# A change to a kernel

A Trainium2 kernel in Tile for eight cores. Each change is traced through the code before it is run; then its result is given, and at the end why.

## The inputs

From the reference program:

~~~python
kernel_name = 'mk_decoder_preln_d1_seqx_r4_683c66'
~~~

The reference program's inputs, by name, type and shape, before any split over the cores:

~~~text
x: bfloat16 [32, 128, 256]
ctx_1024: bfloat16 [32, 128, 256]
L0_attn_Wq: bfloat16 [256, 256]
L0_attn_bq: bfloat16 [256]
L0_attn_Wk: bfloat16 [256, 256]
L0_attn_bk: bfloat16 [256]
L0_attn_Wv: bfloat16 [256, 256]
L0_attn_bv: bfloat16 [256]
L0_attn_Wo: bfloat16 [256, 256]
L0_attn_bo: bfloat16 [256]
L0_xattn_Wq: bfloat16 [256, 256]
L0_xattn_Wk: bfloat16 [256, 256]
L0_xattn_Wv: bfloat16 [256, 256]
L0_ffn_w1_w: bfloat16 [1024, 256]
L0_ffn_w1_s: bfloat16 [1024]
L0_ffn_w2_w: bfloat16 [1024, 256]
L0_ffn_w2_s: bfloat16 [1024]
L0_ffn_h1_w: bfloat16 [1024, 1024]
L0_ffn_h1_s: bfloat16 [1024]
L0_ffn_h2_w: bfloat16 [1024, 1024]
L0_ffn_h2_s: bfloat16 [1024]
L0_ffn_w3_w: bfloat16 [256, 1024]
L0_ffn_w3_s: bfloat16 [256]
~~~

## The kernel

This version passes the check below. Parts that the changes do not touch are left out, as marked.

~~~python
from contextlib import ExitStack
from concourse import mybir
F32 = mybir.dt.float32
BF16 = mybir.dt.bfloat16
ACT = mybir.ActivationFunctionType
ALU = mybir.AluOpType
AX = mybir.AxisListType
ENG = mybir.EngineType
GROUPS = [list(range(8))]
EIGHT = ("core_a", "core_b", "hbm")
NB = 4
def input_shard_spec():
    rows = (EIGHT, None)
    vec = (EIGHT,)
    return {
# ... lines 16 to 19 left out
        "L0_ffn_h1_w": rows,
        "L0_ffn_h2_w": rows,
        "L0_ffn_w3_w": rows,
        "L0_ffn_w1_s": vec,
        "L0_ffn_w2_s": vec,
        "L0_ffn_h1_s": vec,
# ... lines 26 to 45 stand in the diff
        self.rels, self.slot, self.t = 0, None, None
# ... lines 47 to 138 stand in the diff
                    cost += 108
                rows = o.rows
# ... lines 141 to 172 stand in the diff
        for d in o.deps:
            if d.eng != o.eng:
                t = max(t, d.end + (0 if d.eng == "X" else 350 if d.eng == "WIRE" or o.eng == "WIRE" else 190))
            elif o.eng not in ("PE", "WIRE"):
                t = max(t, d.end + 125)
        return t
def kernel(tc, ins, outs):
# ... lines 180 to 183 left out
    def idle(slot, n):
        t = pp.tile([128, 512], F32, name="idle", tag=f"p{slot}", bufs=1)
        for _ in range(n):
            pe.matmul(t[:, 0:128], lhsT=zeros["w"][:], rhs=zeros["w"][:], start=True, stop=True)
    plan = Plan(idle)
    op = plan.op
    with ExitStack() as stack:
# ... lines 191 to 198 left out
        class Buf:
            def __init__(self, shape, dtype, name, bufs):
                self.args = (shape, dtype, name, bufs)
                self.t = None
            def __getitem__(self, k):
                if self.t is None:
                    shape, dtype, name, bufs = self.args
# ... lines 206 to 213 left out
        bias = single([128, 3, 256], BF16, "bias")
# ... lines 215 to 223 left out
        x_bf = single([128, NB, 256], BF16, "x_bf")
        ctx_bf = single([128, NB, 256], BF16, "ctx_bf")
        wnat, nat, came = {}, {}, {}
# ... lines 227 to 243 left out
        bo = single([128, 256], BF16, "bo")
# ... lines 245 to 251 left out
        bv = single([128, 256], BF16, "bv")
# ... lines 253 to 268 left out
        v1 = [single([128, 16, 17], BF16, f"v1_{b}") for b in range(NB)]
        v2 = [single([128, 16, 17], BF16, f"v2_{b}") for b in range(NB)]
        negm = [single([128, 4, 32], BF16, f"negm{i}") for i in range(2 * NB)]
        def mk_band():
# ... lines 273 to 275 left out
        def mk_par():
            dve.tensor_reduce(out=par[:], in_=band[:].rearrange("p j a d -> p a j d"), axis=AX.XY, op=ALU.add)
            dve.tensor_scalar(out=parq[:], in0=par[:], scalar1=0.25, scalar2=None, op0=ALU.mult)
        def mk_causal():
# ... lines 280 to 282 left out
        def mk_ones():
            for t in v1 + v2:
                pool.memset(t[:, :, 16:17], 1.0)
        def mk_sel(j):
            def f():
                if j == 0:
                    pool.memset(esel[:], 0.0)
                pool.affine_select(out=esel[:], in_=esel[:], compare_op=ALU.not_equal, fill=1.0,
                                   base=-32 * j, pattern=[[-1, 4], [0, 128]], channel_multiplier=1)
            return f
        def mk_negm():
# ... lines 294 to 325 stand in the diff
        h1a = single([128, 8, 8, 128], BF16, "h1_all")
        h2m = single([128, 8, 128], BF16, "h2_mine")
        h2a = single([128, 8, 8, 128], BF16, "h2_all")
        w3m = single([128, 8, 32], BF16, "w3_mine")
        w3a = single([128, 8, 8, 32], BF16, "w3_all")
        y = single([128, NB, 256], BF16, "y")
# ... lines 332 to 339 left out
        link, landed = {}, []
        def open_link():
            link["cc"] = stack.enter_context(
                tc.collective(replica_groups=GROUPS, shared_outs=[d for d, _ in shared], sems=len(shared)))
        def send(i):
            cc = link["cc"]
# ... lines 346 to 353 stand in the diff
                if extra is None:
# ... lines 355 to 366 stand in the diff
                        for kb in range(2):
                            c = (w * 2 + kb) * 128
# ... lines 369 to 392 stand in the diff
            rs = Buf([128, 1], F32, "rs", 4)
            xn = Buf([128, 256], BF16, "xn", 4)
            def stats():
                dve.bn_stats(out=st[:], in_=src)
            def aggr():
                dve.bn_aggr(out=mv[:], in_=st[:])
            def eps():
                dve.tensor_scalar(out=ve[:], in0=mv[:, 1:2], scalar1=1e-5, scalar2=None, op0=ALU.add)
            def rstd():
                pool.tensor_tensor(out=rs[:], in0=ve[:], in1=halfneg[:], op=ALU.pow)
# ... lines 403 to 421 stand in the diff
                          start=(kb == 0), stop=(kb == 1 and bi is None))
            if bi is not None:
                pe.matmul(ps[:, 0:256], lhsT=ones[:], rhs=bias[:, bi, :], start=False, stop=True)
        def chan_major(ps, col, xT, w, bi=None):
            for mb in range(2):
                dst = ps[:, col + mb * 128 : col + mb * 128 + 128]
                for kb in range(2):
                    pe.matmul(dst, lhsT=w(kb, mb), rhs=xT[:, kb, :],
                              start=(kb == 0), stop=(kb == 1 and bi is None))
                if bi is not None:
                    pe.matmul(dst, lhsT=bias[:, bi, mb * 128 : mb * 128 + 128], rhs=ones[:], start=False, stop=True)
        def plain(n):
# ... lines 434 to 441 stand in the diff
                chan_major(bk, 0, cT, plain("xattn_Wk"))
            def even():
                (dve.tensor_scalar_mul if ("kT", b) in ON_DVE else act.mul)(flat(kT[:, b, 0]), bk[:, 0:256], 0.25)
            def odd():
                if ("kT1", b) in ON_DVE:
                    dve.tensor_scalar(out=flat(kT[:, b, 1]), in0=bk[:, 0:256], scalar1=parq[:, 1:2], scalar2=None, op0=ALU.mult)
                else:
                    act.mul(out=flat(kT[:, b, 1]), in_=bk[:, 0:256], mul=parq[:, 1:2])
# ... lines 450 to 463 stand in the diff
                    if first:
                        psum(o)
                    for blk in range(2):
                        for pr in range(2):
                            h, c = blk * 8 + j * 2 + pr, (blk * 2 + pr) * 128
                            pe.matmul(o[:, h * 17 : h * 17 + 17], lhsT=pts[j][:, c : c + 128],
                                      rhs=v[:, h, :], start=True, stop=True)
# ... lines 471 to 484 stand in the diff
            qm = Buf([128, 2, 128], BF16, "qm", 3)
            def mqk():
                psum(q)
                chan_major(q, 0, xT, plain("attn_Wq"), 0)
                chan_major(q, 256, xT, plain("attn_Wk"), 1)
            def mv():
                psum(sv)
                tok_major(sv, xT, "attn_Wv", 2 if V_BIAS[b] == "e" else None)
            def vadd(eng, src):
                return lambda: eng.tensor_tensor(out=v1[b][:, :, 0:16], in0=heads(src()), in1=heads(bv[:]), op=ALU.add)
            def phi():
                dve.scalar_tensor_tensor(out=flat(qk[:]), in0=e[:], scalar=1.0, in1=q[:], op0=ALU.min, op1=ALU.max)
            def odd():
                if b in ODD_ACT:
# ... lines 499 to 520 stand in the diff
                    for p in range(2):
                        for j in range(4):
                            if blk == 0 and p == 0:
                                psum(sb[j])
                            g = slice(32 * j, 32 * j + (32 if p else 16))
                            c = (blk * 2 + p) * 128
# ... lines 527 to 537 stand in the diff
                return lambda: act.copy(out=flat(pts[j][:]), in_=sb[j][:])
            def on_sbuf(j):
                return lambda: dve.tensor_tensor(out=flat(pts[j][:]), in0=flat(pts[j][:]), in1=flat(causal[:]), op=ALU.mult)
            def on_pool(j):
                return lambda: pool.affine_select(out=pts[j][:], in_=pts[j][:], compare_op=ALU.is_ge, fill=0.0,
                                                  base=0, pattern=[[0, 4], [1, 128]], channel_multiplier=-1)
            done = {}
            for how in "pds":
                for j in range(4):
# ... lines 547 to 559 stand in the diff
                def __init__(self, p):
# ... lines 561 to 568 stand in the diff
            def floor():
                dve.tensor_scalar(out=den[:], in0=hv(o)[:, :, 16:17], scalar1=1e-6, scalar2=None, op0=ALU.add)
            def inv():
                dve.reciprocal(out=rec[:], in_=den[:])
# ... lines 573 to 605 stand in the diff
                    for p in range(2):
                        for j in range(4):
                            if blk == 0 and p == 0:
                                psum(sb[j])
                            g = slice(32 * j, 32 * j + (32 if p else 16))
# ... lines 611 to 623 stand in the diff
                    return lambda: dve.tensor_reduce(out=nm[:, j, 0:4], in_=sb[j][:].rearrange("p (s k) -> p s k", s=4),
                                                     axis=AX.X, op=ALU.max, negate=True)
                tb = Bank("mm", BF16)
                nmT = Buf([128, 128], BF16, "nmT", 3)
                def mt():
                    psum(tb)
                    pe.transpose(tb[:, 0:128], flat(nm[:]), ident[:])
                def scores():
# ... lines 632 to 638 left out
                def shift():
                    for s in range(4):
                        for j in js:
                            g = slice(32 * j, 32 * j + 32)
                            pe.matmul(ab[j][:, s * 128 : s * 128 + 128], lhsT=esel[g, s, :], rhs=nmT[g, :],
# ... lines 644 to 660 stand in the diff
                dve.reciprocal(out=rec[:], in_=hv(o)[:, :, 16:17])
            def norm():
                dve.tensor_tensor(out=heads(ao[:]), in0=hv(o)[:, :, 0:16],
                                  in1=rec[:].broadcast_to([128, 16, 16]), op=ALU.mult)
# ... lines 665 to 675 stand in the diff
            hB = single([128, 8, 128], BF16, f"hB{b}")
# ... lines 677 to 683 stand in the diff
                    psum(ps)
                    for i in range(2):
                        for w in range(2):
                            c = (w * 2 + i) * 128
                            for kb in range(2):
                                pe.matmul(ps[:, c : c + 128], lhsT=fa[:, m0 + i, w, kb, :], rhs=x3T[:, b, kb, :],
                                          start=(kb == 0), stop=(kb == 1))
                def half():
                    dve.scalar_tensor_tensor(out=flat(t[:]), in0=flat(g[:]), scalar=1.0, in1=ps[:, 0:256],
                                             op0=ALU.add, op1=ALU.mult)
                def gate():
                    dve.tensor_tensor(out=flat(hA[:, m0 : m0 + 2, :]), in0=ps[:, 256:512], in1=flat(t[:]), op=ALU.mult)
                def up():
# ... lines 697 to 711 stand in the diff
                    def mm(k0, ps=ps, m0=m0):
                        def fn():
                            if k0 == 0:
                                psum(ps)
                            for i in range(4):
                                for kb in (k0, k0 + 1):
                                    pe.matmul(ps[:, i * 128 : i * 128 + 128], lhsT=wa[:, m0 + i, kb, :], rhs=src[:, kb, :],
                                              start=(kb == 0 and i == 0), stop=(kb == 7 and i == 3))
                        return fn
                    def gelu(ps=ps, m0=m0):
# ... lines 722 to 734 stand in the diff
                    def fn():
                        if k0 == 0:
                            psum(ps)
                        for kb in range(k0, k1):
                            pe.matmul(ps[:, 0 : c1 - c0], lhsT=hC[:, kb, :], rhs=w3a[:, c0 // 32 : c1 // 32, kb, :],
                                      start=(kb == 0), stop=(kb == 7))
                    return fn
                def add(ps=ps, c0=c0, c1=c1):
                    dve.tensor_tensor(out=y[:, b, c0:c1], in0=ps[:, 0 : c1 - c0], in1=x2[:, b, c0:c1], op=ALU.add)
                def give(i=i, c0=c0, c1=c1):
                    send(4 + b + i)
# ... lines 746 to 756 stand in the diff
        prep("attn_Wo", "Wo")
        prep("xattn_Wk", "xWk")
        prep("xattn_Wv", "xWv")
        prep("xattn_Wq", "xWq")
# ... lines 761 to 763 left out
        for b in range(NB):
            kr, vr = ctx_side(b)
            x3.append(attn2(b, attn1(b), kr, vr))
# ... lines 767 to 771 stand in the diff
~~~

## The check

Each version is built for the chip and then run in the instruction-level simulator with its race detector on. The run must end, and the outputs must be finite and agree with the reference within bounds. A version can fail by a data race, a semaphore race, a deadlock, NaN or inf, wrong values, a read of memory that it has not written, or a refusal by the build. The simulator fills memory that was never written with NaN and refuses most reads of bytes that still belong to an earlier tile. Tile gives a tile its slot at its first write; tiles of one tag take their slots in the order in which the code first writes them, while other ready work may be reordered; a deadlock over slots is found when the kernel is built.

## Change 1, to the kernel above

~~~diff
--- before.py
+++ after.py
@@ -26,20 +26,42 @@
         "L0_ffn_h2_s": vec,
         "L0_ffn_w3_s": vec,
     }
-STAGGER = 12000
-SWITCH, ROWS = 3000, 0
-ORDER = {}
-for _n in ("ln1", "qk", "v1", "s1", "mask1", "pv1", "o1", "ln2", "q2", "l2", "max2", "st2", "exp2", "pv2", "ln3",
-           "ctxk", "ctxv", "silu", "h1", "h2", "w3", "fw"):
-    ORDER.update({(_n, _b): 0 for _b in range(NB)})
-ORDER.update({_n: 0 for _n in ("Wq", "Wk", "Wv", "Wo", "xWk", "xWv", "xWq")})
-ON_DVE = {"Wq"}
-MASKS = ["ddps"] * NB
-X2_POOL = set()
-GATE_POOL = set()
-V_BIAS = ["e"] * NB
-ODD_ACT = set()
+ON_DVE = {
+    ("aT", 0), ("aT", 1), ("cT", 1), ("cT", 2), ("fw", 1), ("fw", 3), ("kT", 1), ("kT1", 1), ("kT1", 2),
+    ("nmT", 0), ("nmT", 2), ("q2", 2), ("q2", 3), ("x3T", 1), ("x3T", 2), ("x3T", 3), ("xT1", 2),
+}
+MASKS = ["dspp", "dppp", "dppp", "dppp"]
+X2_POOL = {0, 1, 2}
+GATE_POOL = {(0, 0), (0, 2), (1, 0), (1, 2), (2, 0), (2, 2), (3, 0), (3, 2)}
+V_BIAS = ["e", "p", "e", "e"]
+ODD_ACT = {2, 3}
 HALVES = set()
+SEQUENCE = [
+    0, 2, 1, 3, 52, 9, 53, 12, 54, 130, 55, 10, 131, 13, 132, 14, 56, 133, 11, 209, 57, 210, 134, 58, 287, 15, 135,
+    59, 211, 288, 136, 212, 289, 290, 137, 213, 60, 8, 291, 18, 61, 138, 63, 240, 64, 62, 45, 139, 83, 46, 65, 66,
+    214, 162, 141, 140, 67, 71, 16, 69, 68, 215, 72, 25, 22, 70, 30, 142, 144, 73, 17, 145, 143, 74, 24, 75, 76,
+    148, 152, 77, 216, 150, 78, 149, 79, 146, 80, 151, 217, 40, 81, 147, 82, 23, 218, 84, 4, 19, 153, 154, 85, 155,
+    156, 219, 123, 47, 157, 86, 20, 49, 158, 222, 5, 87, 223, 48, 88, 159, 228, 89, 124, 292, 160, 293, 7, 31, 161,
+    21, 90, 163, 6, 32, 224, 91, 294, 92, 35, 225, 226, 230, 93, 33, 36, 227, 94, 164, 34, 95, 229, 37, 165, 96,
+    125, 99, 318, 50, 51, 26, 97, 38, 220, 27, 98, 295, 202, 28, 100, 221, 127, 101, 103, 102, 203, 104, 296, 204,
+    105, 41, 166, 167, 206, 107, 231, 168, 232, 233, 42, 234, 106, 235, 109, 43, 236, 108, 169, 110, 44, 111, 237,
+    297, 112, 205, 170, 113, 300, 171, 114, 301, 238, 126, 302, 172, 29, 115, 308, 207, 173, 280, 239, 303, 128,
+    116, 304, 241, 117, 306, 118, 242, 119, 208, 243, 174, 129, 307, 175, 281, 298, 120, 244, 285, 39, 305, 177,
+    299, 121, 282, 122, 245, 309, 178, 310, 311, 284, 246, 312, 363, 283, 176, 286, 358, 366, 313, 179, 364, 368,
+    361, 365, 359, 182, 314, 369, 367, 360, 372, 315, 180, 362, 247, 181, 316, 373, 370, 248, 317, 183, 371, 249,
+    319, 374, 185, 381, 320, 184, 250, 321, 382, 187, 322, 323, 383, 186, 251, 324, 375, 188, 189, 252, 253, 325,
+    384, 257, 326, 376, 385, 256, 377, 254, 378, 255, 190, 191, 379, 327, 192, 193, 258, 328, 380, 259, 260, 194,
+    329, 261, 391, 265, 195, 392, 196, 197, 393, 198, 386, 263, 199, 387, 264, 200, 394, 262, 201, 401, 395, 330,
+    331, 411, 332, 388, 334, 402, 389, 404, 403, 412, 406, 390, 405, 413, 415, 407, 414, 409, 266, 267, 408, 268,
+    416, 269, 424, 270, 410, 271, 396, 417, 272, 397, 418, 425, 273, 426, 398, 333, 427, 399, 274, 400, 419, 275,
+    428, 335, 276, 420, 336, 277, 421, 337, 422, 278, 338, 423, 279, 339, 458, 341, 444, 454, 429, 445, 430, 447,
+    446, 342, 431, 448, 340, 449, 459, 344, 462, 452, 460, 450, 345, 346, 343, 434, 451, 455, 461, 435, 453, 456,
+    436, 457, 437, 463, 438, 464, 465, 347, 467, 348, 466, 349, 432, 350, 477, 433, 351, 478, 352, 353, 439, 354,
+    440, 355, 468, 441, 356, 469, 442, 357, 443, 470, 501, 471, 492, 502, 497, 503, 493, 495, 487, 494, 498, 479,
+    496, 499, 490, 488, 480, 500, 504, 472, 481, 489, 473, 491, 474, 475, 510, 476, 511, 512, 513, 505, 514, 506,
+    507, 508, 482, 509, 483, 520, 484, 521, 485, 522, 486, 515, 516, 517, 518, 523, 519, 524, 525, 530, 526, 531,
+    527, 532, 528, 533, 529, 534,
+]
 class Bank:
     def __init__(self, kind, dtype=F32):
         self.kind, self.dtype = kind, dtype
@@ -47,92 +69,46 @@
     def __getitem__(self, k):
         return self.t[k]
 class Op:
-    def __init__(self, eng, cost, fn, deps, prio, acq, rel, table, rows):
-        self.eng, self.cost, self.fn, self.deps, self.prio = eng, cost, fn, deps, prio
+    def __init__(self, eng, cost, fn, deps, acq, rel, table, rows):
+        self.eng, self.cost, self.fn, self.deps = eng, cost, fn, deps
         self.acq, self.rel, self.table, self.rows = acq, rel, table, rows
-        self.end, self.due = None, 0
+        self.end = None
 class Plan:
     KINDS = {"mm": (0, 1, 2, 3), "f": (2, 3, 0, 1), "s": (4, 5, 6, 7)}
     def __init__(self, idle):
         self.ops = []
         self.idle = idle
-    def op(self, eng, cost, fn, deps=(), prio=0, acq=(), rel=(), table=None, rows=False):
-        o = Op(eng, cost, fn, [d for d in deps if d is not None], (prio, len(self.ops)), list(acq), list(rel), table, rows)
+    def op(self, eng, cost, fn, deps=(), acq=(), rel=(), table=None, rows=False):
+        o = Op(eng, cost, fn, [d for d in deps if d is not None], list(acq), list(rel), table, rows)
         for b in o.rel:
             b.rels += 1
         self.ops.append(o)
         return o
     def at(self, t):
-        o = Op("X", 0, None, [], (0, 0), [], [], None, False)
+        o = Op("X", 0, None, [], [], [], None, False)
         o.end = t
         return o
-    def order(self):
+    def order(self, sequence):
         free = {e: 0.0 for e in ("PE", "ACT", "DVE", "POOL", "WIRE")}
         slot_free = [0.0] * 8
         table, rows = "exp", False
         s_left = sum(1 for o in self.ops if any(b.kind == "s" for b in o.acq))
-        f_begun = False
         out = []
-        users = {}
-        for o in reversed(self.ops):
-            o.way = o.cost + 190 + max(getattr(o, "way", 0), o.due)
-            for d in o.deps:
-                d.way = max(getattr(d, "way", 0), o.way)
-        for o in self.ops:
-            o.prio = (o.prio[0] - o.way, o.prio[1])
-            o.missing = 0
-            for d in o.deps:
-                if d.eng != "X":
-                    o.missing += 1
-                    users.setdefault(id(d), []).append(o)
-        ready = [o for o in self.ops if o.missing == 0]
-        for o in ready:
-            o.after = self.after(o)
-        def slots_for(banks):
-            pick, t = [], 0.0
-            for b in banks:
-                allowed = list(self.KINDS[b.kind])
-                if b.kind == "f" and s_left == 0:
-                    allowed += self.KINDS["s"]
-                allowed = [i for i in allowed if i not in pick]
-                if not allowed:
-                    return None, None
-                i = min(allowed, key=lambda i: slot_free[i])
-                if slot_free[i] == float("inf"):
-                    return None, None
-                pick.append(i)
-                t = max(t, slot_free[i])
-            return pick, t
-        while ready:
-            best = {}
-            for o in ready:
-                t = max(free[o.eng], o.after)
-                pick = []
-                if o.acq:
-                    pick, tb = slots_for(o.acq)
-                    if pick is None:
-                        continue
-                    t = max(t, tb + 190)
-                best.setdefault(o.eng, []).append((t, o, pick))
-            choice = None
-            for e, cand in best.items():
-                t0 = min(c[0] for c in cand)
-                now = [c for c in cand if c[0] <= t0 + 60]
-                c = min(now, key=lambda c: self.rank(c[1], table, rows))
-                soon = [h for h in cand if h[1].prio < c[1].prio and t0 + 60 < h[0] < c[0] + c[1].cost - 60 and h[0] < t0 + 350]
-                if soon:
-                    h = min(soon, key=lambda h: self.rank(h[1], table, rows))
-                    c = min((x for x in now if x[0] + x[1].cost <= h[0] + 60), key=lambda x: self.rank(x[1], table, rows), default=h)
-                if choice is None or c[0] < choice[0]:
-                    choice = c
-            t, o, pick = choice
+        for i in sequence:
+            o = self.ops[i]
+            t, pick = max(free[o.eng], self.after(o)), []
+            for b in o.acq:
+                allowed = self.KINDS[b.kind] + (self.KINDS["s"] if b.kind == "f" and s_left == 0 else ())
+                pick.append(min((i for i in allowed if i not in pick), key=lambda i: slot_free[i]))
+                t = max(t, slot_free[pick[-1]] + 190)
+            assert t < float("inf"), "no bank"
             cost = o.cost
             if o.eng == "PE":
                 begun = max(free["PE"], 700)
                 n = int((t - begun - 50) / 107 if t < 5000 else (t - begun - 100) * 0.85 / 66)
                 unused = [i for i in range(8) if i not in pick and slot_free[i] <= begun]
                 if n > 0 and unused:
-                    out.append(Op("PE", 0, lambda n=n, i=unused[0]: self.idle(i, n), [], 0, [], [], None, False))
+                    out.append(lambda n=n, i=unused[0]: self.idle(i, n))
                 if t < 5000:
                     cost *= 1.62
                 if o.rows and not rows:
@@ -141,32 +117,19 @@
             if o.table and o.table != table:
                 cost += 1283
                 table = o.table
-            o.start = t
             o.end = t + cost
             free[o.eng] = o.end
             for b, i in zip(o.acq, pick):
                 b.slot, b.done = i, 0.0
                 slot_free[i] = float("inf")
-                f_begun = f_begun or b.kind == "f"
-            if any(b.kind == "s" for b in o.acq):
-                s_left -= 1
+            s_left -= any(b.kind == "s" for b in o.acq)
             for b in o.rel:
                 b.rels -= 1
                 b.done = max(b.done, o.end)
                 if b.rels == 0:
                     slot_free[b.slot] = b.done
-            ready.remove(o)
-            for u in users.get(id(o), ()):
-                u.missing -= 1
-                if u.missing == 0:
-                    u.after = self.after(u)
-                    ready.append(u)
-            out.append(o)
+            out.append(o.fn)
         return out
-    @staticmethod
-    def rank(o, table, rows):
-        late = SWITCH if o.table and o.table != table else ROWS if o.rows and not rows else 0
-        return o.prio[0] + late, o.prio[1]
     @staticmethod
     def after(o):
         t = 0.0
@@ -294,32 +257,32 @@
             for b in range(NB):
                 for t in negm[2 * b : 2 * b + (2 if b in HALVES else 1)]:
                     pool.memset(t[:], 0.0)
-        c_band = op("POOL", 1057, mk_band, prio=0)
-        c_par = op("DVE", 399, mk_par, [c_band], prio=0)
-        c_causal = op("POOL", 1165, mk_causal, prio=0)
-        c_ones = op("POOL", 568, mk_ones, [c_causal], prio=0)
-        c_sel = [op("POOL", 579 if j else 1165, mk_sel(j), [plan.at(7000)], prio=0) for j in range(4)]
-        c_negm = op("POOL", 540 + 135 * len(HALVES), mk_negm, [plan.at(7000)], prio=0)
+        c_band = op("POOL", 1057, mk_band)
+        c_par = op("DVE", 399, mk_par, [c_band])
+        c_causal = op("POOL", 1165, mk_causal)
+        c_ones = op("POOL", 568, mk_ones, [c_causal])
+        c_sel = [op("POOL", 1165, mk_sel(0), [plan.at(7000)])]
+        c_sel += [op("POOL", 579, mk_sel(j), c_sel[:]) for j in range(1, 4)]
+        c_negm = op("POOL", 540 + 135 * len(HALVES), mk_negm, [plan.at(7000)])
         wT, wready = {}, {}
-        def evac(key, prio, n, dst, src, deps, rel, half=False):
+        def evac(key, n, dst, src, deps, rel, half=False):
             if key in ON_DVE:
                 cost = (n / 1.92 if half else n / 0.96) + 66
-                return op("DVE", cost, lambda: dve.tensor_copy(out=dst(), in_=src()), deps, prio, rel=rel)
-            return op("ACT", n / 1.2 + 51, lambda: act.copy(out=dst(), in_=src()), deps, prio, rel=rel)
+                return op("DVE", cost, lambda: dve.tensor_copy(out=dst(), in_=src()), deps, rel=rel)
+            return op("ACT", n / 1.2 + 51, lambda: act.copy(out=dst(), in_=src()), deps, rel=rel)
         def flat(t):
             return t.rearrange("p a b -> p (a b)")
         def prep(n, key):
             wT[n] = single([128, 2, 256], BF16, n + "T")
             b = Bank("mm", BF16)
-            prio = ORDER[key]
             def mm():
                 psum(b)
                 for kb in range(2):
                     for mb in range(2):
                         c = kb * 256 + mb * 128
                         pe.transpose(b[:, c : c + 128], wnat[n][:, mb, kb * 128 : kb * 128 + 128], ident[:])
-            t = op("PE", 264, mm, [came[n]], prio, acq=[b])
-            wready[n] = evac(key, prio, 512, lambda: flat(wT[n][:]), lambda: b[:, 0:512], [t], [b], True)
+            t = op("PE", 264, mm, [came[n]], acq=[b])
+            wready[n] = evac(key, 512, lambda: flat(wT[n][:]), lambda: b[:, 0:512], [t], [b], True)
         fm = single([128, 2, 2, 128], BF16, "w12_mine")
         fa = single([128, 8, 2, 2, 128], BF16, "w12_all")
         h1m = single([128, 8, 128], BF16, "h1_mine")
@@ -346,8 +309,8 @@
             d, s = shared[i]
             inc = cc.remote_dma_broadcast_einops(d, s, remote_sem=cc.sems[i], repeat="R p f -> S p R f")
             cc.wait_inc(cc.sems[i], inc, acquire=[d])
-        c_link = op("POOL", 200, open_link, prio=0)
-        def scaled(n, prio, extra=None):
+        c_link = op("POOL", 200, open_link)
+        def scaled(n, extra=None):
             t, s = nat[n]
             o = single(list(t.shape), BF16, n + "sc")
             def f():
@@ -355,12 +318,11 @@
                     dve.tensor_scalar(out=o[:], in0=t[:], scalar1=s[:], scalar2=None, op0=ALU.mult)
                 else:
                     dve.tensor_scalar(out=o[:], in0=t[:], scalar1=s[:], scalar2=extra, op0=ALU.mult, op1=ALU.mult)
-            return o, op("DVE", 129 + t.shape[1] * 0.261, f, [came[n]], prio)
+            return o, op("DVE", 129 + t.shape[1] * 0.261, f, [came[n]])
         def ffn_weight(i):
             b = Bank("mm", BF16)
-            prio = ORDER["fw", i]
             if i == 0:
-                srcs = [scaled("w1", prio, 0.5), scaled("w2", prio)]
+                srcs = [scaled("w1", 0.5), scaled("w2")]
                 def mm():
                     psum(b)
                     for w, (o, _) in enumerate(srcs):
@@ -369,24 +331,24 @@
                             pe.transpose(b[:, c : c + 128], o[:, kb * 128 : kb * 128 + 128], ident[:])
                 cols, dst = 512, shared[0][1]
             else:
-                srcs = [scaled(("h1", "h2", "w3")[i - 1], prio)]
+                srcs = [scaled(("h1", "h2", "w3")[i - 1])]
                 p = 32 if i == 3 else 128
                 cols, dst = 8 * p, shared[i][1]
                 def mm():
                     psum(b)
                     for kb in range(8):
                         pe.transpose(b[:, kb * p : kb * p + p], srcs[0][0][:, kb * 128 : kb * 128 + 128], ident[0:p, 0:p])
-            t = op("PE", 260 if i == 0 else 500, mm, [o for _, o in srcs], prio, acq=[b])
-            e = evac(("fw", i), prio, cols, lambda: dst, lambda: b[:, 0:cols], [t], [b], True)
-            g = op("POOL", 100, lambda: send(i), [e, c_link], prio)
-            landed.append(op("WIRE", cols * 5.69, lambda: None, [g], prio))
+            t = op("PE", 260 if i == 0 else 500, mm, [o for _, o in srcs], acq=[b])
+            e = evac(("fw", i), cols, lambda: dst, lambda: b[:, 0:cols], [t], [b], True)
+            g = op("POOL", 100, lambda: send(i), [e, c_link])
+            landed.append(op("WIRE", cols * 5.69, lambda: None, [g]))
         x1 = single([128, NB, 256], F32, "x1")
         x2 = single([128, NB, 256], F32, "x2")
         kT = single([128, NB, 2, 2, 128], BF16, "kT")
         x3T = single([128, NB, 2, 128], BF16, "x3T")
         def heads(t):
             return t.rearrange("p (h d) -> p h d", h=16)
-        def layernorm(src, deps, prio, cost=323):
+        def layernorm(src, deps, cost=323):
             st = Buf([128, 6], F32, "st", 4)
             mv = Buf([128, 2], F32, "mv", 4)
             ve = Buf([128, 1], F32, "ve", 4)
@@ -403,19 +365,19 @@
             def norm():
                 dve.tensor_scalar(out=xn[:], in0=src, scalar1=mv[:, 0:1], scalar2=rs[:],
                                   op0=ALU.subtract, op1=ALU.mult)
-            a = op("DVE", 335, stats, deps, prio)
-            a = op("DVE", 75, aggr, [a], prio)
-            a = op("DVE", 70, eps, [a], prio)
-            r = op("POOL", 505, rstd, [a], prio - 60)
-            return xn, op("DVE", cost, norm, [r], prio)
-        def flip(src, ready, dst, prio, key):
+            a = op("DVE", 335, stats, deps)
+            a = op("DVE", 75, aggr, [a])
+            a = op("DVE", 70, eps, [a])
+            r = op("POOL", 505, rstd, [a])
+            return xn, op("DVE", cost, norm, [r])
+        def flip(src, ready, dst, key):
             b = Bank("mm", BF16)
             def mm():
                 psum(b)
                 for kb in range(2):
                     pe.transpose(b[:, kb * 128 : kb * 128 + 128], src[:, kb * 128 : kb * 128 + 128], ident[:])
-            t = op("PE", 130, mm, ready, prio, acq=[b])
-            return evac(key, prio, 256, dst, lambda: b[:, 0:256], [t], [b], True)
+            t = op("PE", 130, mm, ready, acq=[b])
+            return evac(key, 256, dst, lambda: b[:, 0:256], [t], [b], True)
         def tok_major(ps, xT, w, bi=None):
             for kb in range(2):
                 pe.matmul(ps[:, 0:256], lhsT=xT[:, kb, :], rhs=wT[w][:, kb, :],
@@ -434,8 +396,7 @@
             return lambda kb, mb: wT[n][:, kb, mb * 128 : mb * 128 + 128]
         def ctx_side(b):
             cT = Buf([128, 2, 128], BF16, "cT", 3)
-            pk, pw = ORDER["ctxk", b], ORDER["ctxv", b]
-            f = flip(ctx_bf[:, b, :], [came["ctx"]], lambda: flat(cT[:]), min(pk, pw), ("cT", b))
+            f = flip(ctx_bf[:, b, :], [came["ctx"]], lambda: flat(cT[:]), ("cT", b))
             bk, bv = Bank("mm"), Bank("mm")
             def mk():
                 psum(bk)
@@ -450,14 +411,15 @@
             def mv():
                 psum(bv)
                 tok_major(bv, cT, "xattn_Wv")
-            t = op("PE", 264, mk, [f, wready["xattn_Wk"]], pk, acq=[bk])
-            k = [op("DVE", 335, even, [t], pk, rel=[bk]) if ("kT", b) in ON_DVE else op("ACT", 264, even, [t], pk, rel=[bk]),
-                 op("DVE", 394, odd, [t, c_par], pk, rel=[bk]) if ("kT1", b) in ON_DVE
-                 else op("ACT", 357, odd, [t, c_par], pk, rel=[bk])]
-            t = op("PE", 264, mv, [f, wready["xattn_Wv"]], pw, acq=[bv])
-            v = evac(("v2", b), pw, 256, lambda: v2[b][:, :, 0:16], lambda: heads(bv[:, 0:256]), [t, c_ones], [bv])
+            t = op("PE", 264, mk, [f, wready["xattn_Wk"]], acq=[bk])
+            k = [op("DVE", 335, even, [t], rel=[bk]) if ("kT", b) in ON_DVE
+                 else op("ACT", 264, even, [t], rel=[bk]),
+                 op("DVE", 394, odd, [t, c_par], rel=[bk]) if ("kT1", b) in ON_DVE
+                 else op("ACT", 357, odd, [t, c_par], rel=[bk])]
+            t = op("PE", 264, mv, [f, wready["xattn_Wv"]], acq=[bv])
+            v = evac(("v2", b), 256, lambda: v2[b][:, :, 0:16], lambda: heads(bv[:, 0:256]), [t, c_ones], [bv])
             return k, v
-        def pv(pts, ready, extra, v, prio):
+        def pv(pts, ready, extra, v):
             o = Bank("mm")
             def mm(j, first):
                 def fn():
@@ -471,14 +433,14 @@
                 return fn
             ts = []
             for i, j in enumerate(ready):
-                ts.append(op("PE", 86, mm(j, i == 0), [ready[j], extra] + ts[-1:], prio, acq=[o] if i == 0 else ()))
+                ts.append(op("PE", 86, mm(j, i == 0), [ready[j], extra] + ts[-1:], acq=[o] if i == 0 else ()))
             return o, ts[-1]
         def hv(o):
             return o[:, 0:272].rearrange("p (h e) -> p h e", e=17)
         def attn1(b):
-            xn, r = layernorm(x_bf[:, b, :], [came["x"]], ORDER["ln1", b], 256)
+            xn, r = layernorm(x_bf[:, b, :], [came["x"]], 256)
             xT = Buf([128, 2, 128], BF16, "xT", 4)
-            f = flip(xn, [r], lambda: flat(xT[:]), ORDER["ln1", b], ("xT1", b))
+            f = flip(xn, [r], lambda: flat(xT[:]), ("xT1", b))
             q, sv = Bank("mm"), Bank("mm")
             e = Buf([128, 512], BF16, "e", 2)
             qk = Buf([128, 4, 128], BF16, "qk", 3)
@@ -499,22 +461,21 @@
                     act.mul(out=qm[:], in_=qk[:, 0:2, :], mul=par[:, 1:2])
                 else:
                     dve.tensor_scalar(out=qm[:], in0=qk[:, 0:2, :], scalar1=par[:, 1:2], scalar2=None, op0=ALU.mult)
-            prio = ORDER["qk", b]
-            t = op("PE", 792, mqk, [f, wready["attn_Wq"], wready["attn_Wk"], came["bias"]], prio, acq=[q])
+            t = op("PE", 792, mqk, [f, wready["attn_Wq"], wready["attn_Wk"], came["bias"]], acq=[q])
             x = op("ACT", 571, lambda: act.activation(out=e[:], in_=q[:], func=ACT.Exp, bias=minus[:]),
-                   [t], prio, table="exp")
-            ph = op("DVE", 602, phi, [x], prio, rel=[q])
-            ph = op("ACT", 400, odd, [ph, c_par], prio) if b in ODD_ACT else op("DVE", 196, odd, [ph, c_par], prio)
-            pw = ORDER["v1", b]
-            t = op("PE", 393 if V_BIAS[b] == "e" else 264, mv, [f, wready["attn_Wv"]], pw, acq=[sv])
+                   [t], table="exp")
+            ph = op("DVE", 602, phi, [x], rel=[q])
+            ph = (op("ACT", 400, odd, [ph, c_par]) if b in ODD_ACT
+                  else op("DVE", 196, odd, [ph, c_par]))
+            t = op("PE", 393 if V_BIAS[b] == "e" else 264, mv, [f, wready["attn_Wv"]], acq=[sv])
             if V_BIAS[b] == "e":
-                vr = evac(("v1", b), pw, 256, lambda: v1[b][:, :, 0:16], lambda: heads(sv[:, 0:256]), [t, c_ones], [sv])
+                vr = evac(("v1", b), 256, lambda: v1[b][:, :, 0:16], lambda: heads(sv[:, 0:256]), [t, c_ones], [sv])
             elif V_BIAS[b] == "v":
-                vr = op("DVE", 335, vadd(dve, lambda: sv[:, 0:256]), [t, c_ones, came["bo"]], pw, rel=[sv])
+                vr = op("DVE", 335, vadd(dve, lambda: sv[:, 0:256]), [t, c_ones, came["bo"]], rel=[sv])
             else:
                 vb = Buf([128, 256], BF16, "vb", 2)
-                vr = evac(("v1", b), pw, 256, lambda: vb[:], lambda: sv[:, 0:256], [t], [sv])
-                vr = op("POOL", 623, vadd(pool, lambda: vb[:]), [vr, c_ones, came["bo"]], pw)
+                vr = evac(("v1", b), 256, lambda: vb[:], lambda: sv[:, 0:256], [t], [sv])
+                vr = op("POOL", 623, vadd(pool, lambda: vb[:]), [vr, c_ones, came["bo"]])
             sb = [Bank("s") for j in range(4)]
             def ms(blk):
                 def fn():
@@ -527,11 +488,9 @@
                             pe.matmul(sb[j][:, c : c + 128], lhsT=qk[g, 2 + blk, :],
                                       rhs=qm[g, blk, :] if p else qk[g, blk, :], start=True, stop=True)
                 return fn
-            prio = ORDER["s1", b]
-            t = op("PE", 132, ms(0), [ph], prio, acq=sb, rows=True)
-            t = op("PE", 132, ms(1), [t], prio, rows=True)
+            t = op("PE", 132, ms(0), [ph], acq=sb, rows=True)
+            t = op("PE", 132, ms(1), [t], rows=True)
             pts = [Buf([128, 4, 128], BF16, "pt", 12) for j in range(4)]
-            prio = ORDER["mask1", b]
             def on_dve(j):
                 return lambda: dve.tensor_tensor(out=flat(pts[j][:]), in0=sb[j][:], in1=flat(causal[:]), op=ALU.mult)
             def on_act(j):
@@ -547,13 +506,13 @@
                     if MASKS[b][j] != how:
                         continue
                     if how == "d":
-                        done[j] = op("DVE", 602, on_dve(j), [t, c_causal], prio, rel=[sb[j]])
+                        done[j] = op("DVE", 602, on_dve(j), [t, c_causal], rel=[sb[j]])
                         continue
-                    c = op("ACT", 478, on_act(j), [t], prio, rel=[sb[j]])
+                    c = op("ACT", 478, on_act(j), [t], rel=[sb[j]])
                     if how == "p":
-                        done[j] = op("POOL", 579, on_pool(j), [c], prio - 55)
+                        done[j] = op("POOL", 579, on_pool(j), [c])
                     else:
-                        done[j] = op("DVE", 335, on_sbuf(j), [c, c_causal], prio)
+                        done[j] = op("DVE", 335, on_sbuf(j), [c, c_causal])
             ranks = sorted(range(4), key=lambda j: "dps".index(MASKS[b][j]))
             done = {j: done[j] for j in ranks}
             class Flat:
@@ -561,8 +520,7 @@
                     self.p = p
                 def __getitem__(self, k):
                     return flat(self.p[:])[k]
-            prio = ORDER["pv1", b]
-            o, t = pv([Flat(p) for p in pts], done, vr, v1[b], prio)
+            o, t = pv([Flat(p) for p in pts], done, vr, v1[b])
             den = Buf([128, 16, 1], F32, "den", 2)
             rec = Buf([128, 16, 1], F32, "rec", 2)
             ao = Buf([128, 256], BF16, "ao", 3)
@@ -573,33 +531,31 @@
             def norm():
                 dve.tensor_tensor(out=heads(ao[:]), in0=hv(o)[:, :, 0:16],
                                   in1=rec[:].broadcast_to([128, 16, 16]), op=ALU.mult)
-            n = op("DVE", 81, floor, [t], prio)
-            n = op("DVE", 169, inv, [n], prio)
-            n = op("DVE", 335, norm, [n], prio, rel=[o])
+            n = op("DVE", 81, floor, [t])
+            n = op("DVE", 169, inv, [n])
+            n = op("DVE", 335, norm, [n], rel=[o])
             aT = Buf([128, 2, 128], BF16, "aT", 3)
-            prio = ORDER["o1", b]
-            f = flip(ao, [n], lambda: flat(aT[:]), prio, ("aT", b))
+            f = flip(ao, [n], lambda: flat(aT[:]), ("aT", b))
             w = Bank("mm")
             def mo():
                 psum(w)
                 tok_major(w, aT, "attn_Wo")
             xr = op("POOL", 623, lambda: pool.tensor_tensor(out=x1[:, b, :], in0=x_bf[:, b, :], in1=bo[:], op=ALU.add),
-                    [r, came["bo"]], ORDER["ln1", b] + 5)
-            t = op("PE", 264, mo, [f, wready["attn_Wo"]], prio, acq=[w])
+                    [r, came["bo"]])
+            t = op("PE", 264, mo, [f, wready["attn_Wo"]], acq=[w])
             return op("DVE", 335, lambda: dve.tensor_tensor(out=x1[:, b, :], in0=w[:, 0:256], in1=x1[:, b, :], op=ALU.add),
-                      [t, xr], prio, rel=[w])
+                      [t, xr], rel=[w])
         def attn2(b, ready, kr, vr):
-            xn, r = layernorm(x1[:, b, :], [ready], ORDER["ln2", b])
+            xn, r = layernorm(x1[:, b, :], [ready])
             xT = Buf([128, 2, 128], BF16, "xT", 4)
-            f = flip(xn, [r], lambda: flat(xT[:]), ORDER["ln2", b], ("xT2", b))
+            f = flip(xn, [r], lambda: flat(xT[:]), ("xT2", b))
             qb = Bank("mm")
             q = Buf([128, 2, 128], BF16, "q2", 3)
             def mq():
                 psum(qb)
                 chan_major(qb, 0, xT, plain("xattn_Wq"))
-            prio = ORDER["q2", b]
-            t = op("PE", 264, mq, [f, wready["xattn_Wq"]], prio, acq=[qb])
-            qr = evac(("q2", b), prio, 256, lambda: flat(q[:]), lambda: qb[:, 0:256], [t], [qb])
+            t = op("PE", 264, mq, [f, wready["xattn_Wq"]], acq=[qb])
+            qr = evac(("q2", b), 256, lambda: flat(q[:]), lambda: qb[:, 0:256], [t], [qb])
             sb = [Bank("s") for j in range(4)]
             def ml(blk):
                 def fn():
@@ -611,13 +567,11 @@
                             c = (blk * 2 + p) * 128
                             pe.matmul(sb[j][:, c : c + 128], lhsT=q[g, blk, :], rhs=kT[g, b, p, blk, :], start=True, stop=True)
                 return fn
-            prio = ORDER["l2", b]
-            t = op("PE", 132, ml(0), [qr] + kr, prio, acq=sb, rows=True)
-            t = op("PE", 132, ml(1), [t], prio, rows=True)
+            t = op("PE", 132, ml(0), [qr] + kr, acq=sb, rows=True)
+            t = op("PE", 132, ml(1), [t], rows=True)
             parts = [(0, 1), (2, 3)] if b in HALVES else [(0, 1, 2, 3)]
             ab = [Bank("s") for j in range(4)]
             pts = [Buf([128, 512], BF16, "pt2", 12) for j in range(4)]
-            prio = ORDER["max2", b]
             def cross(js, nm):
                 rows = slice(32 * js[0], 32 * js[-1] + 32)
                 def mx(j):
@@ -644,17 +598,16 @@
                                       start=False, stop=(s == 3))
                 def ex(j):
                     return lambda: act.activation(out=pts[j][:], in_=ab[j][:], func=ACT.Exp)
-                m = [op("DVE", 598, mx(j), [t, c_negm], ORDER["max2", b], rel=[sb[j]]) for j in js]
-                u = op("PE", 66, mt, m, ORDER["max2", b], acq=[tb])
-                nr = evac(("nmT", b), ORDER["max2", b], 128, lambda: nmT[rows, :], lambda: tb[rows, 0:128], [u], [tb], True)
-                u = op("PE", 264 if len(js) == 4 else 200, scores, m, ORDER["st2", b], acq=[ab[j] for j in js], rows=True)
-                u = op("PE", 264 if len(js) == 4 else 172, shift, [u, nr] + c_sel, ORDER["st2", b], rows=True)
-                return {j: op("ACT", 478, ex(j), [u], ORDER["exp2", b], rel=[ab[j]], table="exp") for j in js}
+                m = [op("DVE", 598, mx(j), [t, c_negm], rel=[sb[j]]) for j in js]
+                u = op("PE", 66, mt, m, acq=[tb])
+                nr = evac(("nmT", b), 128, lambda: nmT[rows, :], lambda: tb[rows, 0:128], [u], [tb], True)
+                u = op("PE", 264 if len(js) == 4 else 200, scores, m, acq=[ab[j] for j in js], rows=True)
+                u = op("PE", 264 if len(js) == 4 else 172, shift, [u, nr] + c_sel, rows=True)
+                return {j: op("ACT", 478, ex(j), [u], rel=[ab[j]], table="exp") for j in js}
             done = {}
             for i, js in enumerate(parts):
                 done.update(cross(js, negm[b * 2 + i]))
-            prio = ORDER["pv2", b]
-            o, t = pv(pts, done, vr, v2[b], prio)
+            o, t = pv(pts, done, vr, v2[b])
             rec = Buf([128, 16, 1], F32, "rec", 2)
             ao = Buf([128, 256], F32, "ao2", 2)
             def inv():
@@ -665,11 +618,12 @@
             def add():
                 eng = pool if b in X2_POOL else dve
                 eng.tensor_tensor(out=x2[:, b, :], in0=ao[:], in1=x1[:, b, :], op=ALU.add)
-            n = op("DVE", 165, inv, [t], prio)
-            n = op("DVE", 335, norm, [n], prio, rel=[o])
-            n = op("POOL", 650, add, [n], prio - 60) if b in X2_POOL else op("DVE", 335, add, [n], prio)
-            xn, r = layernorm(x2[:, b, :], [n], ORDER["ln3", b])
-            return flip(xn, [r], lambda: flat(x3T[:, b]), ORDER["ln3", b], ("x3T", b))
+            n = op("DVE", 165, inv, [t])
+            n = op("DVE", 335, norm, [n], rel=[o])
+            n = (op("POOL", 650, add, [n]) if b in X2_POOL
+                 else op("DVE", 335, add, [n]))
+            xn, r = layernorm(x2[:, b, :], [n])
+            return flip(xn, [r], lambda: flat(x3T[:, b]), ("x3T", b))
         outv = out.rearrange("(r b) s d -> b s r d", r=8)
         def ffn(b, ready):
             hA = single([128, 8, 128], BF16, f"hA{b}")
@@ -677,7 +631,6 @@
             hC = hA
             def silu(m0):
                 ps = Bank("f")
-                prio = ORDER["silu", b]
                 g = Buf([128, 2, 128], F32, "g", 3)
                 t = Buf([128, 2, 128], F32, "t", 3)
                 def mm():
@@ -697,15 +650,15 @@
                     act.copy(out=flat(u[:]), in_=ps[:, 256:512])
                 def gate_pool():
                     pool.tensor_tensor(out=flat(hA[:, m0 : m0 + 2, :]), in0=flat(u[:]), in1=flat(t[:]), op=ALU.mult)
-                a = op("PE", 528, mm, [ready, landed[0]], prio, acq=[ps])
-                h = op("ACT", 264, lambda: act.activation(out=flat(g[:]), in_=ps[:, 0:256], func=ACT.Tanh), [a], prio)
-                h = op("DVE", 335, half, [h], prio, rel=[ps])
+                a = op("PE", 528, mm, [ready, landed[0]], acq=[ps])
+                h = op("ACT", 264, lambda: act.activation(out=flat(g[:]), in_=ps[:, 0:256], func=ACT.Tanh), [a])
+                h = op("DVE", 335, half, [h], rel=[ps])
                 if (b, m0) in GATE_POOL:
                     u = Buf([128, 2, 128], F32, "u", 3)
-                    c = op("ACT", 264, up, [a], prio, rel=[ps])
-                    return op("POOL", 650, gate_pool, [h, c], prio - 50)
-                return op("DVE", 335, gate, [h], prio, rel=[ps])
-            def layer(wa, src, deps, dst, prio, there):
+                    c = op("ACT", 264, up, [a], rel=[ps])
+                    return op("POOL", 650, gate_pool, [h, c])
+                return op("DVE", 335, gate, [h], rel=[ps])
+            def layer(wa, src, deps, dst, there):
                 done = []
                 for m0 in (0, 4):
                     ps = Bank("f")
@@ -722,13 +675,12 @@
                         act.activation(out=flat(dst[:, m0 : m0 + 4, :]), in_=ps[:], func=ACT.Gelu)
                     t = None
                     for i in range(4):
-                        t = op("PE", 528, mm(2 * i), [t, deps[i], there], prio, acq=[ps] if i == 0 else ())
-                    done.append(op("ACT", 478, gelu, [t], prio, rel=[ps], table="gelu"))
+                        t = op("PE", 528, mm(2 * i), [t, deps[i], there], acq=[ps] if i == 0 else ())
+                    done.append(op("ACT", 478, gelu, [t], rel=[ps], table="gelu"))
                 return [done[0], done[0], done[1], done[1]]
             d = [silu(m0) for m0 in range(0, 8, 2)]
-            d = layer(h1a, hA, d, hB, ORDER["h1", b], landed[1])
-            d = layer(h2a, hB, d, hC, ORDER["h2", b], landed[2])
-            prio = ORDER["w3", b]
+            d = layer(h1a, hA, d, hB, landed[1])
+            d = layer(h2a, hB, d, hC, landed[2])
             for i, (c0, c1) in enumerate([(0, 128), (128, 256)] if b == NB - 1 else [(0, 256)]):
                 ps = Bank("f")
                 def mm(k0, k1, ps=ps, c0=c0, c1=c1):
@@ -746,11 +698,11 @@
                     if c1 == 256:
                         sp.dma_start(out=outv[b], in_=every[b][:])
                 n = c1 - c0
-                t = op("PE", n * 2.06, mm(0, 4), [d[0], landed[3]], prio, acq=[ps])
-                t = op("PE", n * 2.06, mm(4, 8), [t, d[2]], prio)
-                t = op("DVE", 66 + n / 0.96, add, [t], prio, rel=[ps])
-                g = op("POOL", 100, give, [t], prio)
-                op("WIRE", n * 5.69, lambda: None, [g], prio).due = (NB - 1 - b) * STAGGER
+                t = op("PE", n * 2.06, mm(0, 4), [d[0], landed[3]], acq=[ps])
+                t = op("PE", n * 2.06, mm(4, 8), [t, d[2]])
+                t = op("DVE", 66 + n / 0.96, add, [t], rel=[ps])
+                g = op("POOL", 100, give, [t])
+                op("WIRE", n * 5.69, lambda: None, [g])
         prep("attn_Wq", "Wq")
         prep("attn_Wk", "Wk")
         prep("attn_Wv", "Wv")
@@ -767,5 +719,5 @@
         for b in range(NB):
             ffn(b, x3[b])
         with tc.manual_schedule(engines={ENG.PE, ENG.Activation, ENG.DVE, ENG.Pool}):
-            for o in plan.order():
-                o.fn()
+            for issue in plan.order(SEQUENCE):
+                issue()
~~~

### Trace

1. Hunks in order.
 - Constants: `ORDER`, `STAGGER`, `SWITCH`, `ROWS` go. `ON_DVE`, `MASKS`, `X2_POOL`, `GATE_POOL`, `V_BIAS`, `ODD_ACT` get new values. `SEQUENCE` arrives.
 - `Op`/`Plan`: `prio` and `due` go; `order(sequence)` replays indices and returns functions. It touches PSUM tags `p0`..`p7`.
 - Constant ops: `c_sel` j=1..3 now depend on `c_sel[0]` (tile `esel`).
 - `evac`, `prep`, `scaled`, `ffn_weight`, `layernorm`, `flip`, `ctx_side`, `pv`, `attn1`, `attn2`, `ffn`: the `prio` argument goes; the bodies stay.
 - Last hunk: `for issue in plan.order(SEQUENCE): issue()`.

2. Signatures. `op(eng, cost, fn, deps, acq, rel, ...)` is called with `acq=`/`rel=` by keyword everywhere printed. `Op("X", 0, None, [], [], [], None, False)` gives eight arguments for eight parameters. `evac(("fw", i), cols, ...)`, `layernorm(x_bf[:, b, :], [came["x"]], 256)`, `flip(src, ready, dst, key)` and `layer(h1a, hA, d, hB, landed[1])` match their new definitions. No printed line still reads a removed name. `self.KINDS[b.kind] + (...)` adds tuples. Closed.

3. What do the indices mean? `at` does not append, so 0 is `c_band`, 1 `c_par`, 2 `c_causal`, 3 `c_ones`, 4-7 `c_sel`, 8 `c_negm`, 9 `c_link`. The seven `prep` calls take 10-23. Lines 761-763 are left out; four `ffn_weight` calls make 6+5+5+5 = 21 ops, 24-44. Then `ctx_side(0)` is 45-51, `attn1(0)` 52-85, `attn2(0)` 86-122, `ctx_side(1)` 123-129. `attn1(1)` is 130-164, one longer for `V_BIAS` "p" while `MASKS` "dppp" keeps seven mask ops. `attn2(1)` is 165-201, batch 2 is 202-279, batch 3 is 280-357. `ffn(b)` has 18+10+10+5 = 43 ops: 358, 401, 444, 487, and the last has 48, ending at 534. The list's maximum is 534, so the layout fits.

4. Is any op replayed before a dependency? `after` would add to `d.end` = None and stop the build. First trips: 2 before 3, 0 before 1; 52, 53, 54, 55, 56, 57, 58; 59 needs 58, 11, 13, all earlier. 65 needs 62. `pv` of batch 0 uses the order d,p,p,s: 74 needs 71 and 64, 75 needs 68, 76 needs 70, 77 needs 73; all earlier. Batch 1: 153 needs 152 and 143, 154 needs 147, 155 needs 149, 156 needs 151; earlier. 95 needs 94, 48, 49; earlier. 104 needs 102, 103 and 4-7; 5, 7, 6 come long before.

5. Middle and end. 174 needs 173, 126, 127; 363 needs 122 and 29; 381 needs 362 and 34; 384 needs 375, listed before it; 391 needs 380 and 39; 396 needs 390 and 44. Entry 381 before 376 is legal: the two halves of a layer use separate banks. 252 needs 205, 206; 330 needs 283, 284, 329. 336 needs 332-335, with 333 and 335 ahead. 463 needs 453; 479 needs 471; 510-513 need 491, 496, 500, 504; 520 needs 509; 525 needs 519 and 526 needs 524. All are met.

6. Can the `c_sel` comprehension see itself? `c_sel[:]` runs while `c_sel` still holds only op 4, since `+=` applies after the list is built. So 5, 6, 7 depend on op 4, which holds the `memset`. The order 5, 7, 6 fills different diagonals of `esel`, so it does not matter.

7. Does "no bank" fire? Count open "mm"/"f" banks on 0-3. At 22: 18, 141, 16, 22 = 4; 142 frees one, 17 another. At 216: 18, 22, 74, 216 = 4; 80 frees before 81. At 20: 153, 123, 47, 20 = 4, then 48/49 free one. At 220: 294, 125, 26, 220; 27 frees before 202; 221 frees before 101, which makes 4. At 109: 125, 204, 231, 109 = 4. At 368: 309, 363, 358, 368 = 4. At 248: 368, 372, 316, 248 = 4. At 376: 381, 188, 326, 376 = 4. Never a fifth.

8. The "s" banks: 144 follows 67, 69, 71, 72; 222 follows 146-152's reads; 95 follows 224, 226, 228, 230; 103 follows 97-100; 300 follows 105-108; 174 follows 302, 304, 306, 308; 182, 252, 260, 330, 338 likewise. After 338, "f" may take 4-7. Does 344 ("mm" only) find a slot in 0-3? Before it 458, 444, 454, 429 and 449 acquire; 447/446 release 444's slot. 341's score bank frees earlier than 444's chain of matmul, tanh and multiply, so 449 or one before it takes that bank and a slot in 0-3 remains. Closed.

9. Rotating buffers: could a first write wait on a read issued later? `xT` (4): the fifth write, 92, follows 63, batch 0's last reader; 327 follows 298. `cT` (3): 281 follows 50. `e` (2): 217 follows 61. `qk`/`qm` (3): 296/297 follow 66. `pt` (12): 302 follows 77. `pt2`: 340-342 follow 112. `q2` and `nmT` (3): 329 and 337 follow 103/104. `t` (3) in `ffn(3)`: 503, 494, 499 are written, 496 frees one before 499, and 489 comes after 504. Every slot is freed earlier in the issued order, so no cycle.

10. `hC = hA`: does a second-layer gelu overwrite `hA` before the first layer reads it? 390 and 395 follow 376-379 and 381-384; 433 and 438 follow 419-428. It does not.

11. New engine choices. `gate_pool` multiplies SBUF `u` and `t`, `add` on Pool reads SBUF `ao2` and `x1`, `vadd(pool, ...)` reads `vb` and `bv`. None is PSUM, which the Trainium skill's PSUM page bars to GpSimd. `up` and the `vb` copy evacuate first, on ACT. DVE copies of PSUM for `cT`, `aT`, `nmT`, `x3T` write SBUF and have one PSUM input. `ODD_ACT` passes a per-partition `par[:, 1:2]`, an ACTIVATE scale per the ScalarE page. The load of `bv` is in left-out lines.

12. Sends now go 1, 2, 0, 3, each on its own `cc.sems[i]`, after `c_link`, and the same on every core; readers of `fa` and the others follow their `landed` op. New space is small: `u` 3 x 1 KiB, `vb` 2 x 512 B. No total can be formed.

13. Weighing: the list respects dependencies, banks and buffers. The riskiest new access is 143, Pool's add of `vb` and `bv` into `v1[1]`; it is issued after 142 and 3 and before 153. No fault is found, so a pass is the forecast.

Verdict before the run: it passes the check (chance of passing: 90 in 100).

### Result

The version passed the check.

## Why change 1 passed

A near version read memory that it had not written, or went out of bounds:

~~~text
concourse.bass_interp.WorkerFailure: Worker process crashed during simulation: 1 (exit code 1), 2 (exit code 1), 3 (exit code 1), 4 (exit code 1), 5 (exit code 1), 6 (exit code 1), 7 (exit code 1), 8 (exit code 1)
Worker 1 raised RuntimeError: Attempt to read data for sbuf tensor esel_170 (id: 38) accessed memory that's uninitialized
(The other workers' errors are in this exception's `raised`, and on stderr.)
~~~

From that version to this one:

~~~diff
--- before.py
+++ after.py
@@ -28,38 +28,38 @@
     }
 ON_DVE = {
-    ("aT", 2), ("cT", 1), ("kT1", 0), ("kT1", 3), ("nmT", 0), ("nmT", 2), ("nmT", 3), ("q2", 2), ("q2", 3),
-    ("x3T", 1), ("x3T", 2), ("xT1", 1), ("xT2", 0), ("xT2", 3), "Wo", "Wv", "xWv",
+    ("aT", 0), ("aT", 1), ("cT", 1), ("cT", 2), ("fw", 1), ("fw", 3), ("kT", 1), ("kT1", 1), ("kT1", 2),
+    ("nmT", 0), ("nmT", 2), ("q2", 2), ("q2", 3), ("x3T", 1), ("x3T", 2), ("x3T", 3), ("xT1", 2),
 }
 MASKS = ["dspp", "dppp", "dppp", "dppp"]
-X2_POOL = {1}
+X2_POOL = {0, 1, 2}
 GATE_POOL = {(0, 0), (0, 2), (1, 0), (1, 2), (2, 0), (2, 2), (3, 0), (3, 2)}
 V_BIAS = ["e", "p", "e", "e"]
-ODD_ACT = {2}
+ODD_ACT = {2, 3}
 HALVES = set()
 SEQUENCE = [
-    9, 0, 2, 1, 3, 52, 53, 12, 54, 130, 55, 10, 131, 13, 132, 14, 56, 133, 11, 209, 57, 134, 58, 210, 135, 211, 59,
-    212, 136, 287, 45, 288, 137, 213, 60, 15, 8, 289, 46, 63, 61, 7, 138, 141, 162, 62, 214, 142, 139, 64, 65, 240,
-    215, 66, 18, 24, 67, 71, 16, 143, 216, 72, 25, 68, 17, 69, 140, 74, 26, 30, 217, 70, 75, 144, 73, 145, 27, 218,
-    83, 76, 77, 150, 220, 78, 28, 146, 79, 31, 151, 29, 80, 148, 40, 147, 81, 221, 152, 82, 149, 20, 19, 84, 21, 5,
-    219, 153, 85, 154, 155, 32, 156, 6, 222, 86, 223, 47, 157, 290, 87, 22, 158, 226, 88, 123, 159, 89, 23, 124,
-    160, 291, 33, 125, 90, 161, 318, 292, 34, 224, 49, 91, 48, 227, 92, 228, 230, 93, 225, 163, 94, 229, 164, 293,
-    95, 127, 35, 96, 202, 4, 126, 50, 100, 203, 294, 51, 99, 231, 232, 204, 295, 97, 233, 234, 36, 206, 98, 205, 37,
-    165, 101, 103, 235, 102, 236, 166, 104, 167, 237, 298, 38, 168, 105, 296, 280, 39, 238, 107, 239, 109, 169, 281,
-    241, 106, 297, 282, 242, 108, 110, 284, 111, 170, 283, 243, 112, 299, 300, 113, 301, 171, 244, 128, 114, 302,
-    172, 245, 115, 41, 304, 303, 116, 207, 306, 246, 117, 129, 118, 308, 173, 119, 285, 42, 247, 307, 286, 174, 120,
-    175, 208, 309, 310, 43, 248, 179, 305, 121, 44, 122, 177, 249, 311, 363, 178, 358, 366, 176, 364, 368, 359, 365,
-    361, 312, 182, 369, 360, 180, 370, 181, 372, 362, 313, 371, 183, 367, 314, 373, 381, 184, 374, 250, 187, 375,
-    382, 251, 185, 383, 315, 186, 384, 252, 385, 253, 188, 316, 254, 189, 190, 376, 256, 377, 255, 378, 317, 379,
-    257, 319, 380, 258, 191, 260, 259, 320, 261, 192, 391, 193, 264, 321, 392, 194, 322, 393, 323, 324, 195, 394,
-    262, 196, 386, 325, 263, 197, 326, 198, 266, 387, 265, 327, 328, 395, 199, 388, 329, 267, 268, 200, 269, 389,
-    201, 270, 401, 271, 390, 272, 406, 402, 404, 415, 403, 407, 409, 411, 405, 408, 416, 273, 396, 412, 410, 274,
-    397, 275, 413, 276, 330, 414, 331, 419, 335, 420, 398, 421, 333, 399, 424, 417, 400, 425, 418, 277, 426, 332,
-    427, 334, 278, 422, 428, 279, 336, 454, 423, 337, 444, 455, 449, 456, 445, 447, 458, 446, 450, 452, 338, 448,
-    451, 459, 339, 429, 460, 453, 342, 461, 430, 457, 431, 432, 343, 467, 341, 468, 340, 469, 433, 344, 345, 346,
-    347, 470, 348, 349, 434, 350, 435, 471, 351, 436, 352, 353, 437, 354, 462, 438, 355, 463, 464, 465, 356, 439,
-    466, 440, 357, 501, 441, 487, 442, 502, 497, 443, 503, 488, 490, 492, 489, 498, 477, 491, 499, 493, 495, 472,
-    494, 504, 473, 496, 500, 510, 511, 474, 505, 506, 507, 508, 478, 509, 479, 520, 521, 515, 516, 480, 475, 481,
-    512, 476, 513, 482, 514, 483, 522, 484, 517, 485, 518, 486, 523, 519, 524, 530, 525, 526, 531, 527, 532, 528,
-    533, 529, 534,
+    0, 2, 1, 3, 52, 9, 53, 12, 54, 130, 55, 10, 131, 13, 132, 14, 56, 133, 11, 209, 57, 210, 134, 58, 287, 15, 135,
+    59, 211, 288, 136, 212, 289, 290, 137, 213, 60, 8, 291, 18, 61, 138, 63, 240, 64, 62, 45, 139, 83, 46, 65, 66,
+    214, 162, 141, 140, 67, 71, 16, 69, 68, 215, 72, 25, 22, 70, 30, 142, 144, 73, 17, 145, 143, 74, 24, 75, 76,
+    148, 152, 77, 216, 150, 78, 149, 79, 146, 80, 151, 217, 40, 81, 147, 82, 23, 218, 84, 4, 19, 153, 154, 85, 155,
+    156, 219, 123, 47, 157, 86, 20, 49, 158, 222, 5, 87, 223, 48, 88, 159, 228, 89, 124, 292, 160, 293, 7, 31, 161,
+    21, 90, 163, 6, 32, 224, 91, 294, 92, 35, 225, 226, 230, 93, 33, 36, 227, 94, 164, 34, 95, 229, 37, 165, 96,
+    125, 99, 318, 50, 51, 26, 97, 38, 220, 27, 98, 295, 202, 28, 100, 221, 127, 101, 103, 102, 203, 104, 296, 204,
+    105, 41, 166, 167, 206, 107, 231, 168, 232, 233, 42, 234, 106, 235, 109, 43, 236, 108, 169, 110, 44, 111, 237,
+    297, 112, 205, 170, 113, 300, 171, 114, 301, 238, 126, 302, 172, 29, 115, 308, 207, 173, 280, 239, 303, 128,
+    116, 304, 241, 117, 306, 118, 242, 119, 208, 243, 174, 129, 307, 175, 281, 298, 120, 244, 285, 39, 305, 177,
+    299, 121, 282, 122, 245, 309, 178, 310, 311, 284, 246, 312, 363, 283, 176, 286, 358, 366, 313, 179, 364, 368,
+    361, 365, 359, 182, 314, 369, 367, 360, 372, 315, 180, 362, 247, 181, 316, 373, 370, 248, 317, 183, 371, 249,
+    319, 374, 185, 381, 320, 184, 250, 321, 382, 187, 322, 323, 383, 186, 251, 324, 375, 188, 189, 252, 253, 325,
+    384, 257, 326, 376, 385, 256, 377, 254, 378, 255, 190, 191, 379, 327, 192, 193, 258, 328, 380, 259, 260, 194,
+    329, 261, 391, 265, 195, 392, 196, 197, 393, 198, 386, 263, 199, 387, 264, 200, 394, 262, 201, 401, 395, 330,
+    331, 411, 332, 388, 334, 402, 389, 404, 403, 412, 406, 390, 405, 413, 415, 407, 414, 409, 266, 267, 408, 268,
+    416, 269, 424, 270, 410, 271, 396, 417, 272, 397, 418, 425, 273, 426, 398, 333, 427, 399, 274, 400, 419, 275,
+    428, 335, 276, 420, 336, 277, 421, 337, 422, 278, 338, 423, 279, 339, 458, 341, 444, 454, 429, 445, 430, 447,
+    446, 342, 431, 448, 340, 449, 459, 344, 462, 452, 460, 450, 345, 346, 343, 434, 451, 455, 461, 435, 453, 456,
+    436, 457, 437, 463, 438, 464, 465, 347, 467, 348, 466, 349, 432, 350, 477, 433, 351, 478, 352, 353, 439, 354,
+    440, 355, 468, 441, 356, 469, 442, 357, 443, 470, 501, 471, 492, 502, 497, 503, 493, 495, 487, 494, 498, 479,
+    496, 499, 490, 488, 480, 500, 504, 472, 481, 489, 473, 491, 474, 475, 510, 476, 511, 512, 513, 505, 514, 506,
+    507, 508, 482, 509, 483, 520, 484, 521, 485, 522, 486, 515, 516, 517, 518, 523, 519, 524, 525, 530, 526, 531,
+    527, 532, 528, 533, 529, 534,
 ]
 class Bank:
@@ -262,5 +262,6 @@
         c_causal = op("POOL", 1165, mk_causal)
         c_ones = op("POOL", 568, mk_ones, [c_causal])
-        c_sel = [op("POOL", 579 if j else 1165, mk_sel(j), [plan.at(7000)]) for j in range(4)]
+        c_sel = [op("POOL", 1165, mk_sel(0), [plan.at(7000)])]
+        c_sel += [op("POOL", 579, mk_sel(j), c_sel[:]) for j in range(1, 4)]
         c_negm = op("POOL", 540 + 135 * len(HALVES), mk_negm, [plan.at(7000)])
         wT, wready = {}, {}
~~~

The place most easily broken is `esel`. `mk_sel(j)` clears the tile only when `j == 0` (`pool.memset(esel[:], 0.0)`); every call then runs `affine_select` with `in_=esel[:]`, so calls 1 to 3 read the tile they update. In the near version all four ops had the single dependency `plan.at(7000)`, and its `SEQUENCE` issued them as 7, 5, 6, 4. Op 7 is `mk_sel(3)`, so the first instruction on `esel` read bytes nobody had written. The message names that tensor: "sbuf tensor esel_170 ... uninitialized". Without the stop, op 4's late `memset` would also have erased the three diagonals already set.

The passing version has both parts of the remedy: `c_sel += [op("POOL", 579, mk_sel(j), c_sel[:]) for j in range(1, 4)]` ties ops 5 to 7 to op 4, and the list issues 4, 5, 7, 6. The list order alone makes the result right; the dependency makes a wrong list fail in `after`, where `d.end` would still be None. The old kernel had no such edge; its priority counted an op's own cost, so op 4 with the memset (1165 against 579) ranked first.

The deciding rule comes from the code: program order decides what Tile sees as the earlier write, so a replayed list must put the initialising write first. The message confirms it.

On a chip. No chip run of this version is shown, and a pass in the simulator leaves that open.

The trace in hindsight. The forecast was right. Steps 3 to 6 decided it: the numbering puts the `c_sel` ops at 4 to 7, and step 6 finds op 4 holding the `memset` and the others behind it. Step 13 ranks op 143 as the riskiest access, while the near version broke on `esel`. Step 4 is too broad in saying that `after` would stop the build: it adds to `d.end` only across engines or between two ops of ACT, DVE or POOL, so a PE op listed before a PE op it depends on would not be caught there. The pass settles the bank doubt in steps 7 and 8. Step 3 rested on left-out lines 761-763 for the `ffn_weight` calls, and step 11 on the unseen load of `bv`.

To carry over. When a computed order is replaced by a fixed replay list, number the ops and check that an op that initialises a tile under a condition such as `j == 0` comes before its siblings that read that tile, and whether a declared dependency enforces it.
